# A change to a kernel

A Trainium2 kernel in raw Bass. Each change is traced through the code before it is run; then its result is given, and at the end why.

## The kernel

This version passes the check below. Parts that the changes do not touch are left out, as marked.

~~~python
import math
from contextlib import ExitStack
import concourse.bass as bass
from concourse import mybir
F32 = mybir.dt.float32
I32 = mybir.dt.int32
BF16 = mybir.dt.bfloat16
ALU = mybir.AluOpType
ACT = mybir.ActivationFunctionType
AX_X = mybir.AxisListType.X
P = 128
N = 3125
D = 256
DE = 64
E = 50000
NT = -(-N // P)
NTAIL = N - (NT - 1) * P
NPAD = NT * P
GE = 7
EG = -(-E // (GE * P))
ET = EG * GE
# ... lines 22 to 37 left out
GT = 5
NG = NT // GT
# ... lines 40 to 49 left out
class Chain:
    def __init__(self, eng, sem, base=0):
        self.eng, self.sem, self.base, self.n = eng, sem, base, 0
    def did(self, ins):
        ins.then_inc(self.sem, 1)
        self.n += 1
    def settle(self):
        self.eng.wait_ge(self.sem, self.base + self.n)
    def step(self, ins):
        self.did(ins)
        self.settle()
class Memory:
    def __init__(self, nc, ctx, tag):
        self.nc, self.ctx, self.tag, self.sems = nc, ctx, tag, []
    def sb(self, name, shape, dt=F32):
        return self.ctx.enter_context(self.nc.sbuf_tensor(f"{self.tag}_{name}", shape, dt))
    def ps(self, name, shape, dt=F32):
        return self.ctx.enter_context(self.nc.psum_tensor(f"{self.tag}_{name}", shape, dt))
    def sem(self, name):
        if not self.sems:
            self.ctx.callback(self.release)
        self.sems.append(self.nc.alloc_semaphore(f"{self.tag}_{name}"))
        return self.sems[-1]
    def release(self):
        self.nc.clear_and_free_semaphores(self.sems)
        self.nc.all_engine_barrier(sem_only=True)
def row(v):
    return v.rearrange("(a n) -> a n", a=1).to_broadcast([P, v.shape[0]])
def at(buf, start, size):
    return buf[:, bass.ds(start, size)]
def refine(c, r, x, tmp):
    dve = c.eng
    c.step(dve.tensor_tensor(tmp[:, :], r[:, :], r[:, :], ALU.mult))
    c.step(dve.tensor_tensor(tmp[:, :], tmp[:, :], x[:, :], ALU.mult))
    c.step(dve.tensor_scalar(tmp[:, :], tmp[:, :], -0.5, 1.5, ALU.mult, ALU.add))
    c.step(dve.tensor_tensor(r[:, :], r[:, :], tmp[:, :], ALU.mult))
# ... lines 86 to 90 left out
        self.ident = m.sb("ident", [P, P])
        self.before = m.sb("before", [P, P])
        self.ones = m.sb("ones", [P, P])
        self.valid = m.sb("valid", [P, NT])
        self.part = m.sb("part", [P, 1])
# ... lines 96 to 118 left out
        def _(act):
            for to, of in pieces:
                act.dma_start(to, of).then_inc(loaded, 16)
# ... lines 122 to 135 left out
def layer_norm(nc, tag, src, dst, gamma=None, beta=None, add=None, table=None, scale=None, sumsq=None, eps=1e-5,
               src_loaded=None, table_stored=None, out=None, edge_sums=None, groups=(), measured=None):
    with ExitStack() as ctx:
        m = Memory(nc, ctx, tag)
        stats = m.sb("stats", [P, NT * 6]) if measured is None else measured
        mean, var, tmp, rstd = (m.sb(n, [P, NT]) for n in ("mean", "var", "tmp", "rstd"))
# ... lines 142 to 144 left out
        chain, var_ready, root_ready = m.sem("chain"), m.sem("var_ready"), m.sem("root_ready")
# ... lines 146 to 149 left out
            gamma_row, beta_row = m.sb("gamma_row", [P, D]), m.sb("beta_row", [P, D])
            shift = m.sb("shift", [P, NT])
            beside = spread(groups, NG)
            affine_loaded, shift_ready, normed = m.sem("affine_loaded"), m.sem("shift_ready"), m.sem("normed")
            add_ready, group_ready, stored = m.sem("add_ready"), m.sem("group_ready"), m.sem("stored")
        block = ctx.enter_context(nc.Block())
        st = stats[:, :].rearrange("p (i s) -> p i s", s=6)
# ... lines 157 to 210 left out
            def _(pe):
                for e in groups:
                    edge_sums.products(pe, e)
            if add is None:
                @block.gpsimd
                def _(pool):
                    for e in range(groups[0] + 2, min(groups[-1] + 3, EG)):
                        edge_sums.gather(pool, e)
# ... lines 219 to 221 left out
            def _(pool):
                pool.wait_ge(affine_loaded, 32)
                for g in range(NG):
                    for e in beside[g]:
                        if e + 2 < EG:
                            edge_sums.gather(pool, e + 2)
                    x = add[:, g * GT * D:(g + 1) * GT * D].rearrange("p (n d) -> p n d", d=D)
                    pool.tensor_tensor(x, x, beta_row[:, :].unsqueeze(1).to_broadcast([P, GT, D]), ALU.add)\
                        .then_inc(add_ready, 1)
# ... lines 231 to 307 left out
        self.step = m.sb("step", [P, EG])
# ... lines 309 to 316 left out
        first = m.sb("first", [P, P])
        base, fits, pads, row_f = m.sb("base", [P, EG]), m.sb("fits", [P, ET]), m.sb("pads", [P, ET]), m.sb("row_f", [P, EG])
# ... lines 319 to 327 left out
        loaded, made, chain = m.sem("loaded"), m.sem("made"), m.sem("chain")
        floated, based, counted, totalled = m.sem("floated"), m.sem("based"), m.sem("counted"), m.sem("totalled")
        hot, summed, root, rooted = m.sem("hot"), m.sem("summed"), m.sem("root"), m.sem("rooted")
        split, joined, tail_cleared = m.sem("split"), m.sem("joined"), m.sem("tail_cleared")
        block = ctx.enter_context(nc.Block())
        @block.sync
        def _(sp):
            for to, of in ((self.src, src), (dst_i, dst), (self.weight, weight)):
                sp.dma_start(to[:, :], of).then_inc(loaded, 16)
            x, X, x_loaded = self.nodes
            load_nodes(sp, x, X, tail_cleared, x_loaded)
        @block.gpsimd
        def _(pool):
            pool.iota(self.node[:, :], pattern=[[1, P]], base=0, channel_multiplier=0,
                      allow_small_or_imprecise_dtypes=True).then_inc(made, 1)
            pool.iota(self.apart[:, :], pattern=[[-1, P]], base=0, channel_multiplier=1,
                      allow_small_or_imprecise_dtypes=True).then_inc(made, 1)
            pool.iota(digit[:, :], pattern=[[1, LOW], [0, HB]], base=0, channel_multiplier=0,
                      allow_small_or_imprecise_dtypes=True).then_inc(made, 1)
            pool.affine_select(out=first[:, :], in_=const.ones[:, :], compare_op=ALU.is_ge, fill=0.0,
                               base=0, pattern=[[0, P]], channel_multiplier=-1).then_inc(made, 1)
# ... lines 349 to 403 left out
        def _(act):
            act.wait_ge(loaded, 48)
            for sums, cleared in self.fills:
                clear_sums(act, const, sums, cleared)
            rows, cleared = self.unused
            for r in rows:
                clear_unused(act, const, r, cleared)
            act.wait_ge(root, 1)
            act.activation(root_of[:, :], degree[:, :], ACT.Sqrt).then_inc(rooted, 1)
# ... lines 413 to 440 left out
def sum_strays(nc, tag, edges, table, sums, cleared, width, weighted, edge_rows=None):
# ... lines 442 to 448 left out
        ready, indexed, gathered, featured, marked, used, added, taken, asked, stored, fitting, begun = (
            m.sem(n) for n in ("ready", "indexed", "gathered", "featured", "marked", "used", "added", "taken", "asked",
                               "stored", "fitting", "begun"))
        block = ctx.enter_context(nc.Block())
# ... lines 453 to 455 left out
        def _(pool):
            with pool.If(strays(pool) <= 0):
                pool.sem_inc(fitting, 1)
            with pool.Else():
                pool.iota(columns[:, :], pattern=[[1, NT * P]], base=0, channel_multiplier=0,
                          allow_small_or_imprecise_dtypes=True).then_inc(ready, 1)
                pool.wait_ge(ready, 2)
                with pool.Fori(0, ET) as t:
                    pool.wait_ge(indexed, t + 1)
                    pool.sem_inc(asked, 1)
                    pool.indirect_dma_start(out=message[:, 0:D], out_offset=None, in_=table,
                                            in_offset=bass.IndirectOffsetOnAxis(ap=index[:, 0:1], axis=0)).then_inc(gathered, 16)
        @block.scalar
        def _(act):
            with act.If(strays(act) <= 0):
                act.sem_inc(fitting, 1)
            with act.Else():
                with act.Fori(0, ET) as t:
                    act.wait_ge(taken, t + 1)
                    act.copy(index[:, 0:1], edges.src[:, bass.ds(t, 1)]).then_inc(indexed, 1)
# ... lines 476 to 534 left out
    def __init__(self, nc, ctx, tag, edges, table, sums, cleared, width, weighted, edge_rows=None):
        sum_strays(nc, tag, edges, table, sums, cleared, width, weighted, edge_rows)
        m = Memory(nc, ctx, tag)
        self.edges, self.table, self.sums, self.cleared = edges, table, sums, cleared
# ... lines 539 to 541 left out
        self.shift = m.sb("shift", [P, RING * P])
# ... lines 543 to 545 left out
        self.counting, self.marked, self.shifted, self.used, self.moved, self.stored, self.asked = (
            m.sem(n) for n in ("counting", "marked", "shifted", "used", "moved", "stored", "asked"))
# ... lines 548 to 628 left out
    def finish(self, sp):
        sp.wait_ge(self.stored, EG * 16)
# ... lines 631 to 633 left out
        norm, inv, short, sq, poly, up, down, tmp = (
            m.sb(n, [P, NT]) for n in ("norm", "inv", "short", "sq", "poly", "up", "down", "tmp"))
        chain, floored, rooted, argued, logged = (m.sem(n) for n in ("chain", "floored", "rooted", "argued", "logged"))
        block = ctx.enter_context(nc.Block())
        @block.gpsimd
        def _(pool):
            edge_sums.gather(pool, 0)
# ... lines 641 to 670 left out
        def _(act):
            act.wait_ge(floored, 1)
            act.activation(norm[:, :], sq[:, :], ACT.Sqrt).then_inc(rooted, 1)
            act.wait_ge(argued, 1)
            for x in (up, down):
                act.activation(x[:, :], x[:, :], ACT.Ln).then_inc(logged, 1)
# ... lines 677 to 683 left out
        rows = m.sb("rows", [P, GT * D])
# ... lines 685 to 687 left out
        loaded, scaled, turning, kept, made, stored = (
            m.sem(n) for n in ("loaded", "scaled", "turning", "kept", "made", "stored"))
        block = ctx.enter_context(nc.Block())
        beside = spread(groups, 3 * NG)
        @block.gpsimd
        def _(pool):
            for g in range(groups[0] + 1, groups[-1] + 2):
                edge_sums.gather(pool, g)
        @block.sync
        def _(sp):
            sp.dma_start(weight[:, :], w).then_inc(loaded, 16)
            edge_sums.feed(sp, groups)
# ... lines 700 to 767 left out
def mixer(nc, const, YT, stats, gamma, beta, FT, sumsq, w_dw, w_pw, w_res, b_res, edge_sums, groups, load_more):
    with ExitStack() as ctx:
# ... lines 770 to 772 left out
        mean, var, root, tmp, bn_scale, bn_shift = (m.sb(n, [P, CH0]) for n in ("mean", "var", "root", "tmp", "bn_scale", "bn_shift"))
# ... lines 774 to 786 left out
        loaded, cleared, chain, dwed, act_chain = (m.sem(n) for n in ("loaded", "cleared", "chain", "dwed", "act_chain"))
# ... lines 788 to 794 left out
        block = ctx.enter_context(nc.Block())
# ... lines 796 to 819 left out
        def _(pool):
            for g in range(groups[0] + 1, EG):
                edge_sums.gather(pool, g)
        @block.vector
        def _(dve):
            c = Chain(dve, chain)
            ts, tt, stt = dve.tensor_scalar, dve.tensor_tensor, dve.scalar_tensor_tensor
# ... lines 827 to 845 left out
            def normed(g):
# ... lines 847 to 861 left out
            def scales(n, k):
# ... lines 863 to 913 left out
        def _(act):
# ... lines 915 to 917 left out
            def normed(g):
# ... lines 919 to 924 left out
            def norm(n, k):
# ... lines 926 to 930 left out
                c.did(act.activation(norms[:, 2 * k + 1:2 * k + 2], sums[:, 2 * k + 1:2 * k + 2], ACT.Sqrt,
                                     bias=sums[:, 2 * k:2 * k + 1]))
# ... lines 933 to 1012 left out
def graph_rows(nc, const, sums, X, FT, sumsq, g_w, g_b, w_loaded, stats):
    AW = D + DE + 1
    with ExitStack() as ctx:
# ... lines 1016 to 1019 left out
        deg, root, norm_in, ntmp = (m.sb(n, [P, NT]) for n in ("deg", "root", "norm_in", "ntmp"))
        sq, norm, inv, tmp = (m.sb(n, [P, NT]) for n in ("sq", "norm", "inv", "tmp"))
        p_turn, p_out = ([m.ps(f"{n}{k}", [P, 512]) for k in range(2)] for n in ("p_turn", "p_out"))
        chain, deg_ready, deg_rooted = (m.sem(n) for n in ("chain", "deg_ready", "deg_rooted"))
        loaded = [m.sem(f"loaded{g}") for g in range(NG)]
        floored, rooted, known, tanhed, inv_ready = (m.sem(n) for n in ("floored", "rooted", "known", "tanhed", "inv_ready"))
        filled = m.sem("filled")
        bent, summed = m.sem("bent"), m.sem("summed")
        turned, kept, made, taken, outed = (m.sem(n) for n in ("turned", "kept", "made", "taken", "outed"))
        block = ctx.enter_context(nc.Block())
        counts = acc[:, :].rearrange("p (i a) -> p i a", a=AW)[:, :, AW - 1]
        @block.sync
        def _(sp):
            for g in range(NG):
                sp.dma_start(acc[:, g * GT * AW:(g + 1) * GT * AW].rearrange("p (i a) -> p i a", a=AW),
                             sums[g * GT * P:(g + 1) * GT * P, :].rearrange("(i p) a -> p i a", p=P)).then_inc(loaded[g], 16)
        @block.gpsimd
        def _(pool):
            for g in range(NG):
                pool.wait_ge(bent, (g + 1) * GT)
                x = X[:, g * GT * D:(g + 1) * GT * D]
                pool.tensor_tensor(x, x, FT[:, g * GT * D:(g + 1) * GT * D], ALU.add).then_inc(summed, 1)
# ... lines 1042 to 1066 left out
        def _(dve):
            c = Chain(dve, chain)
            ts, tt, stt = dve.tensor_scalar, dve.tensor_tensor, dve.scalar_tensor_tensor
# ... lines 1070 to 1142 left out
def keys_and_values(nc, const, XN, XNT, kv, kw, weights_loaded, kv_bias, edge_sums, groups):
    with ExitStack() as ctx:
# ... lines 1145 to 1148 left out
        loaded, chain, turned, kept, kv_made, cut, exped, k_ready, summed = (
            m.sem(n) for n in ("loaded", "chain", "turned", "kept", "kv_made", "cut", "exped", "k_ready", "summed"))
        block = ctx.enter_context(nc.Block())
# ... lines 1152 to 1155 left out
        def _(sp):
            sp.dma_start(kb[:, :], row(kv_bias)).then_inc(loaded, 16)
            edge_sums.feed(sp, groups)
        @block.gpsimd
        def _(pool):
            for e in range(0, groups[-1] + 2):
                edge_sums.gather(pool, e)
        @block.vector
        def _(dve):
            c = Chain(dve, chain)
            ts, tt, stt = dve.tensor_scalar, dve.tensor_tensor, dve.scalar_tensor_tensor
# ... lines 1167 to 1194 left out
        def _(act):
            def keep(n):
                act.wait_ge(turned, n + 1)
                act.copy(halves(XNT[:, :])[:, :, n * P:(n + 1) * P], halves(p_x[n % 2][:, 0:D])).then_inc(kept, 1)
            keep(0)
            for i in range(NT):
                if i + 1 < NT:
                    keep(i + 1)
                for e in beside[i]:
                    edge_sums.move(act, e)
                act.wait_ge(cut, i + 1)
                act.activation(neg[i % 2][:, :], neg[i % 2][:, :], ACT.Exp).then_inc(exped, 1)
# ... lines 1207 to 1242 left out
def attend(nc, const, XN, XNT, kv, q_w, q_bias, o_w, o_bias, stats, edge_sums, groups):
    HW = P + HEADS // 2
    with ExitStack() as ctx:
# ... lines 1246 to 1253 left out
        loaded, chain, q_made, cut, exped, q_ready, summed, o_ready, turned, kept, made, taken, headed = (
            m.sem(n) for n in ("loaded", "chain", "q_made", "cut", "exped", "q_ready", "summed", "o_ready", "turned",
                               "kept", "made", "taken", "headed"))
        block = ctx.enter_context(nc.Block())
# ... lines 1258 to 1260 left out
        def _(sp):
            sp.dma_start(qw[:, :], q_w).then_inc(loaded, 16)
            sp.dma_start(qb[:, :], q_bias).then_inc(loaded, 16)
            sp.dma_start(ow[:, :], o_w).then_inc(loaded, 16)
            sp.dma_start(ob[:, :], row(o_bias)).then_inc(loaded, 16)
            edge_sums.feed(sp, groups)
        @block.gpsimd
        def _(pool):
            for e in range(groups[0] + 1, groups[-1] + 2):
                edge_sums.gather(pool, e)
        @block.vector
        def _(dve):
# ... lines 1273 to 1296 left out
            def quotient(i):
                k = i % 2
                dve.wait_ge(summed, i + 1)
# ... lines 1300 to 1304 left out
                for h in range(2):
                    last = tt(o[k][:, h * P:(h + 1) * P].rearrange("p (h e) -> p h e", e=32),
# ... lines 1307 to 1310 left out
                last.then_inc(o_ready, 1)
# ... lines 1312 to 1354 left out
        def _(pe):
# ... lines 1356 to 1365 left out
            def attended(i):
# ... lines 1367 to 1373 left out
                mm.then_inc(summed, 1)
# ... lines 1375 to 1402 left out
def feed_forward(nc, const, XN, X, w1_, w2_, b1, b2, norm_in, norm_out, measured, edge_sums, groups):
    M = FF // P
    with ExitStack() as ctx:
        m = Memory(nc, ctx, "ff")
        b1_, b2_ = m.sb("b1", [P, M]), m.sb("b2", [P, D])
        gamma, beta = ([m.sb(f"{n}{k}", [P, D]) for k in range(2)] for n in ("gamma", "beta"))
        stats = [measured, m.sb("stats", [P, NT * 6])]
        mean, var, root, rstd, shift = ([m.sb(f"{n}{k}", [P, NT]) for k in range(2)] for n in ("mean", "var", "root", "rstd", "shift"))
# ... lines 1411 to 1414 left out
        loaded, chain, turned, kept, h_made, h_ready, made, taken = (
            m.sem(n) for n in ("loaded", "chain", "turned", "kept", "h_made", "h_ready", "made", "taken"))
        rows_loaded, rows_ready = m.sem("rows_loaded"), m.sem("rows_ready")
        var_ready, root_ready, shift_ready, normed = ([m.sem(f"{n}{k}") for k in range(2)] for n in (
            "var_ready", "root_ready", "shift_ready", "normed"))
        block = ctx.enter_context(nc.Block())
        ahead, beside = groups[:FF_AHEAD], spread(groups[FF_AHEAD:], NG * (M // 2 + 1))
        def share(g, part):
            return beside[g * (M // 2 + 1) + part]
        @block.sync
        def _(sp):
            for k, (g_, n_) in enumerate((norm_in, norm_out)):
                sp.dma_start(gamma[k][:, :], row(g_)).then_inc(rows_loaded, 16)
                sp.dma_start(beta[k][:, :], row(n_)).then_inc(rows_loaded, 16)
            sp.dma_start(b1_[:, :], b1).then_inc(loaded, 16)
            sp.dma_start(b2_[:, :], row(b2)).then_inc(loaded, 16)
            edge_sums.feed(sp, groups)
            edge_sums.finish(sp)
        @block.gpsimd
        def _(pool):
            for e in range(groups[0] + 1, EG):
                edge_sums.gather(pool, e)
        @block.vector
        def _(dve):
            c = Chain(dve, chain)
            ts, tt, stt = dve.tensor_scalar, dve.tensor_tensor, dve.scalar_tensor_tensor
            def scales(k, a, b, n):
                st = stats[k][:, :].rearrange("p (i s) -> p i s", s=6)[:, a:b, :]
                mean_, var_, root_, rstd_, shift_ = (x[k][:, a:b] for x in (mean, var, root, rstd, shift))
# ... lines 1444 to 1449 left out
                ts(var_, var_, 1e-5, None, ALU.add).then_inc(var_ready[k], 1)
                dve.wait_ge(root_ready[k], n + 1)
                c.step(dve.reciprocal(rstd_, root_))
                refine(c, rstd_, var_, root_)
                stt(out=shift_, in0=mean_, scalar=-1.0, in1=rstd_, op0=ALU.mult, op1=ALU.mult).then_inc(shift_ready[k], 1)
            def group(b, g):
                return b[:, g * GT * D:(g + 1) * GT * D].rearrange("p (n d) -> p n d", d=D)
            def over(r):
                return r[:, :].unsqueeze(1).to_broadcast([P, GT, D])
            def norm_before(g):
                dve.wait_ge(normed[0], (g + 1) * GT)
                y = group(XN, g)
                c.step(tt(y, y, over(gamma[0]), ALU.mult))
                tt(y, y, over(beta[0]), ALU.add).then_inc(rows_ready, 1)
            def norm_behind(g):
                dve.wait_ge(normed[1], (g + 1) * GT)
# ... lines 1466 to 1503 left out
        def _(act):
# ... lines 1505 to 1511 left out
            def roots(k, a, b, n):
                act.wait_ge(var_ready[k], n + 1)
                act.activation(root[k][:, a:b], var[k][:, a:b], ACT.Sqrt).then_inc(root_ready[k], 1)
            def norm(k, g):
                for i in range(g * GT, (g + 1) * GT):
                    x = XN[:, i * D:(i + 1) * D]
                    act.activation(x, x, ACT.Identity, scale=rstd[k][:, i:i + 1], bias=shift[k][:, i:i + 1]).then_inc(normed[k], 1)
            def hidden(g):
                if g:
                    act.wait_ge(made, g * GT)
                for q in range(M):
                    act.wait_ge(h_made, g * M + q + 1)
                    act.activation(hT[:, q * GN:(q + 1) * GN].rearrange("p (h n) -> p h n", h=2),
                                   p_h[q % 2][:, :].rearrange("p (h n) -> p h n", h=2)[:, :, 0:GH], ACT.Relu,
                                   bias=b1_[:, q:q + 1]).then_inc(h_ready, 1)
# ... lines 1527 to 1533 left out
                    if q == 4 and g:
                        act.wait_ge(shift_ready[1], g)
                        norm(1, g - 1)
            roots(0, 0, NT, 0)
            act.wait_ge(shift_ready[0], 1)
# ... lines 1539 to 1551 left out
            act.wait_ge(shift_ready[1], NG)
# ... lines 1553 to 1597 left out
def neighbour_rows(nc, const, sums, table, XNT, X, gw, g_bias, stats):
    spans = ((0, 5), (5, 10), (10, 15), (15, 20), (20, 23), (23, 25))
    with ExitStack() as ctx:
# ... lines 1601 to 1605 left out
        inv, tmp, sq = m.sb("inv", [P, NT]), m.sb("tmp", [P, NT]), m.sb("sq", [P, NT])
        p_t = [m.ps(f"p_t{k}", [P, 512]) for k in range(2)]
        p_o = [m.ps(f"p_o{k}", [P, 3 * 512]) for k in range(2)]
        loaded = [m.sem(f"loaded{g}") for g in range(NG)]
        chain, staged, turned, kept, made, taken, bent, squared, floored, rooted, known, scaled, added = (
            m.sem(n) for n in ("chain", "staged", "turned", "kept", "made", "taken", "bent", "squared", "floored", "rooted",
                               "known", "scaled", "added"))
        gb_loaded = m.sem("gb_loaded")
        block = ctx.enter_context(nc.Block())
# ... lines 1615 to 1617 left out
        def _(sp):
            for g in range(NG):
                sp.dma_start(rows_of(acc, g), sums[g * GT * P:(g + 1) * GT * P, :].rearrange("(i p) d -> p i d", p=P))\
                    .then_inc(loaded[g], 16)
            for to, k in ((gb, 0), (gb2, 1)):
                sp.dma_start(to[:, :], row(g_bias[k, :])).then_inc(gb_loaded, 16)
        @block.scalar
        def _(act):
# ... lines 1626 to 1637 left out
            def root(s):
                a, b = spans[s]
                act.wait_ge(floored, s + 1)
                act.activation(tmp[:, a:b], sq[:, a:b], ACT.Sqrt).then_inc(rooted, 1)
            def scale(s):
                act.wait_ge(known, s + 1)
                for i in range(*spans[s]):
                    y = acc[:, i * D:(i + 1) * D]
                    act.activation(y, y, ACT.Copy, scale=inv[:, i:i + 1]).then_inc(scaled, 1)
# ... lines 1647 to 1664 left out
        def _(pool):
            for s, (a, b) in enumerate(spans[:-2]):
                pool.wait_ge(scaled, b)
                x = X[:, a * D:b * D]
                pool.tensor_tensor(x, x, acc[:, a * D:b * D], ALU.add).then_inc(added, 1)
        @block.vector
        def _(dve):
            c = Chain(dve, chain)
            ts, tt, stt = dve.tensor_scalar, dve.tensor_tensor, dve.scalar_tensor_tensor
            def stage(g):
                dve.wait_ge(loaded[g], 32)
                u, a = (t[:, g * GT * D:(g + 1) * GT * D] for t in (xn, acc))
                stt(out=u, in0=u, scalar=1.0, in1=a, op0=ALU.add, op1=ALU.mult).then_inc(staged, 1)
            def bend(s):
# ... lines 1679 to 1682 left out
                tt(nb.rearrange("p (i d) -> p i d", d=D), p_o[s % 2][:, 0:(b - a) * D].rearrange("p (i d) -> p i d", d=D),
                   gb[:, :].unsqueeze(1).to_broadcast([P, b - a, D]), ALU.add).then_inc(taken, 1)
                dve.wait_ge(taken, s + 1)
                stt(out=nb, in0=nb, scalar=0.2, in1=nb, op0=ALU.mult, op1=ALU.max).then_inc(bent, 1)
            def scales(s):
                a, b = spans[s]
                dve.wait_ge(squared, b)
                c.step(ts(sq[:, a:b], sumsq[:, a:b], 1e-24, None, ALU.max))
                dve.sem_inc(floored, 1)
                dve.wait_ge(rooted, s + 1)
                c.step(dve.reciprocal(inv[:, a:b], tmp[:, a:b]))
                refine_columns(c, inv, sq, tmp, a, b)
                dve.sem_inc(known, 1)
            def finish(s):
                a, b = spans[s]
                if s < len(spans) - 2:
                    dve.wait_ge(added, s + 1)
                else:
                    dve.wait_ge(scaled, b)
                    x = X[:, a * D:b * D]
                    c.step(tt(x, x, acc[:, a * D:b * D], ALU.add))
                for i in range(a, b):
                    dve.bn_stats(stats[:, i * 6:(i + 1) * 6], X[:, i * D:(i + 1) * D])
# ... lines 1706 to 1721 left out
        def _(pe):
            def turn(i):
# ... lines 1724 to 1726 left out
                for h in range(2):
                    x = i * D + h * P
                    mm = pe.transpose(p_t[i % 2][:, h * P:(h + 1) * P], xn[:, x:x + P], const.ident[:, :])
# ... lines 1730 to 1732 left out
            for s, (a, b) in enumerate(spans):
                if s > 1:
                    pe.wait_ge(taken, s - 1)
                for i in range(a, b):
                    to = p_o[s % 2][:, (i - a) * D:(i - a + 1) * D]
                    for h in range(2):
                        x = h * NPAD + i * P
# ... lines 1740 to 1742 left out
                        mm = pe.matmul(to, uT[i % 3][:, h * P:(h + 1) * P],
                                       gw[:, (2 + h) * D:(3 + h) * D], start=False, stop=(h == 1))
                    mm.then_inc(made, 1)
                    if i + 2 < NT:
                        turn(i + 2)
class Routing:
    def __init__(self, nc, ctx, tag, ne):
        m = Memory(nc, ctx, tag)
# ... lines 1751 to 1756 stand in the diff
        self.weight, self.bias_row = m.sb("weight", [P, 2 * ne]), m.sb("bias_row", [P, ne])
        self.loaded = m.sem("loaded")
    def start_weights(self, nc, w, bias):
        start_loads(nc, [(self.weight[:, :], w)] + ([] if bias is None else [(self.bias_row[:, :], row(bias))]), self.loaded)
    def route(self, nc, const, X, bias, table, measured=None, behind=((), None)):
        with ExitStack() as ctx:
            self.build(nc, Memory(nc, ctx, f"{self.tag}r"), ctx, const, X, bias, table, measured, behind)
    def gates(self, dve, c, asked, exped, biased):
        ts, tt, stt = dve.tensor_scalar, dve.tensor_tensor, dve.scalar_tensor_tensor
        three = lambda b: b[:, :].rearrange("p (i e) -> p i e", e=self.ne)
        first, second = self.first, self.second
        c.step(tt(second[:, :], second[:, :], first[:, :], ALU.subtract))
        if not biased:
            c.step(tt(three(self.logit), three(self.logit), first[:, :].unsqueeze(2).to_broadcast([P, NT, self.ne]), ALU.subtract))
        dve.sem_inc(asked, 1)
        dve.wait_ge(exped, 1)
        if biased:
            c.step(ts(first[:, :], second[:, :], 1.0, None, ALU.add))
            c.step(dve.reciprocal(self.gate[0][:, :], first[:, :]))
            c.step(tt(self.gate[1][:, :], second[:, :], self.gate[0][:, :], ALU.mult))
        else:
            total = self.gate[0]
            c.step(dve.tensor_reduce(total[:, :], three(self.logit), AX_X, ALU.add))
            c.step(dve.reciprocal(total[:, :], total[:, :]))
            c.step(tt(second[:, :], second[:, :], total[:, :], ALU.mult))
            c.step(stt(out=first[:, :], in0=total[:, :], scalar=1e-9, in1=second[:, :], op0=ALU.add, op1=ALU.add))
            c.step(dve.reciprocal(first[:, :], first[:, :]))
            c.step(tt(self.gate[1][:, :], second[:, :], first[:, :], ALU.mult))
            c.step(tt(self.gate[0][:, :], total[:, :], first[:, :], ALU.mult))
# ... lines 1786 to 1788 left out
            act.activation(self.logit[:, :], self.logit[:, :], ACT.Exp)
        act.activation(self.second[:, :], self.second[:, :], ACT.Exp).then_inc(exped, 1)
    def build(self, nc, m, ctx, const, X, bias, table, measured, behind):
        ne, tj = self.ne, self.tiles
        W, HT = NT * ne, (NT + 1) // 2
        NP = HT
        down_too = ne == E0
        weight, bias_row, loaded, logit, first, second = (
# ... lines 1797 to 1803 stand in the diff
        def in_rows(size, dt=F32):
            nonlocal taken_to
            taken_to, first_one = taken_to + (size if dt is F32 else size // 2), taken_to
            assert taken_to <= NT * D
            part = XN[:, first_one:taken_to]
            return part if dt is F32 else part.bitcast(dt)
        work, cand, pos, ends = (in_rows(W) for _ in range(4))
        hot = [in_rows(W) for _ in range(2)]
        pick, big, later = m.sb("pick", [P, NT]), m.sb("big", [P, 1]), m.sb("later", [P, 1])
        number, base, size, until = (m.sb(n, [P, ne]) for n in ("number", "base", "size", "until"))
# ... lines 1814 to 1825 left out
        p_t = [m.ps(f"p_t{k}", [P, 512]) for k in range(3)]
# ... lines 1827 to 1830 left out
        made_c, chain, var_ready, root_ready, tile_ready, stored = (
            m.sem(n) for n in ("made_c", "chain", "var_ready", "root_ready", "tile_ready", "stored"))
# ... lines 1833 to 1835 left out
        block = ctx.enter_context(nc.Block())
# ... lines 1837 to 1843 left out
        st = stats[:, :].rearrange("p (i s) -> p i s", s=6)
# ... lines 1845 to 1847 left out
        def _(pool):
            for to, pattern, start, step in (
                    (number[:, :], [[1, ne]], -64, 0), (code[:, :], [[1, 2 * NT]], 0, 0), (part_1[:, :], [[0, 1]], 1, 1)):
                pool.iota(to, pattern=pattern, base=start, channel_multiplier=step,
                          allow_small_or_imprecise_dtypes=True).then_inc(made_c, 1)
            if down_too:
                pool.wait_ge(stored, NG * 16)
                pool.wait_ge(back, NP)
            for to, size in ((lanes, P), (places, tj)):
                pool.iota(to[:, :], pattern=[[1, size], [0, HT]], base=0, channel_multiplier=0,
                          allow_small_or_imprecise_dtypes=True).then_inc(numbered_c, 1)
            pool.wait_ge(stored, NG * 16)
        @block.sync
        def _(sp):
            for g in range(NG):
                sp.wait_ge(tile_ready, (g + 1) * GT)
                sp.dma_start(table[g * GT * P:(g + 1) * GT * P, :].rearrange("(n p) d -> p n d", p=P),
                             XN[:, g * GT * D:(g + 1) * GT * D].rearrange("p (n d) -> p n d", d=D)).then_inc(stored, 16)
            parts, landed = behind
            if parts:
                sp.wait_ge(stored, NG * 16)
            for to, of in parts:
                sp.dma_start(to, of).then_inc(landed, 16)
        @block.vector
        def _(dve):
            c = Chain(dve, chain)
            ts, tt, stt = dve.tensor_scalar, dve.tensor_tensor, dve.scalar_tensor_tensor
# ... lines 1875 to 1885 left out
            ts(var[:, :], var[:, :], 1e-5, None, ALU.add).then_inc(var_ready, 1)
            dve.wait_ge(root_ready, 1)
            c.step(dve.reciprocal(rstd[:, :], tmp[:, :]))
            refine(c, rstd, var, tmp)
            for i in range(NT):
                ts(XN[:, i * D:(i + 1) * D], X[:, i * D:(i + 1) * D], mean[:, i:i + 1], rstd[:, i:i + 1],
                   ALU.subtract, ALU.mult).then_inc(tile_ready, 1)
            dve.wait_ge(back, NP)
            dve.wait_ge(made_c, 3)
            dve.wait_ge(stored, NG * 16)
# ... lines 1896 to 1968 left out
        def _(act):
# ... lines 1970 to 1982 left out
            act.wait_ge(var_ready, 1)
            act.activation(tmp[:, :], var[:, :], ACT.Sqrt).then_inc(root_ready, 1)
# ... lines 1985 to 1990 left out
        def _(pe):
# ... lines 1992 to 2013 left out
            pe.wait_ge(loaded, 16 if bias is None else 32)
# ... lines 2015 to 2027 left out
            pe.matmul(p_list, later[:, 0:1], const.ident[:, 0:tj + 2], start=True, stop=True).then_inc(named, 1)
# ... lines 2029 to 2040 left out
def gated_experts(nc, const, routing, rows_in, rows_out, up, up_loaded, down, down_loaded):
    with ExitStack() as ctx:
# ... lines 2043 to 2053 left out
        stored = [m.sem(f"stored{k}") for k in range(2)]
        asked, chain, asked_exp, exped = (m.sem(n) for n in ("asked", "chain", "asked_exp", "exped"))
        block = ctx.enter_context(nc.Block())
# ... lines 2057 to 2061 left out
        def _(pool):
# ... lines 2063 to 2071 left out
            def scatter(r):
                for k in range(2):
# ... lines 2074 to 2076 left out
                    pool.indirect_dma_start(
                        out=rows_out, out_offset=bass.IndirectOffsetOnAxis(ap=routing.row_at[:, j:j + 1], axis=0),
                        in_=y[:, k * D:(k + 1) * D], in_offset=None, bounds_check=2 * NPAD - 1,
                        oob_is_err=False).then_inc(stored[k], 16)
# ... lines 2081 to 2086 left out
            for k in range(2):
                pool.wait_ge(stored[k], steps * 16)
# ... lines 2089 to 2136 left out
        def _(act):
            with act.Fori(0, steps) as r:
                for k in range(2):
                    act.wait_ge(h_made, (r * 2 + k + 1) * 2)
                    act.wait_ge(h_ready, r * 2 + k)
                    act.activation(gate_h[:, 0:HM], p_h[k][:, 0:HM], ACT.Silu).then_inc(silued, 1)
                    act.activation(gate_h[0:HR, HM:HM + P], p_h[k][0:HR, 2 * HM:2 * HM + P], ACT.Silu).then_inc(silued, 1)
            routing.exponentials(act, asked_exp, exped, biased=False)
        @block.vector
        def _(dve):
# ... lines 2147 to 2152 left out
            def keep_y(r, k):
                dve.wait_ge(made, r * 2 + k + 1)
                dve.wait_ge(stored[k], r * 16)
# ... lines 2156 to 2181 left out
def relu_experts(nc, const, routing, rows_in, rows_out, up, up_loaded, b1, down, down_loaded, b2):
    HQ = H1 // P
    with ExitStack() as ctx:
# ... lines 2185 to 2190 left out
        loaded, x_turned, x_kept, up_copied, h_made, h_ready, made, kept = (
            m.sem(n) for n in ("loaded", "x_turned", "x_kept", "up_copied", "h_made", "h_ready", "made", "kept"))
        x_loaded = [m.sem(f"x_loaded{k}") for k in range(2)]
        stored = [m.sem(f"stored{k}") for k in range(2)]
        asked, chain, asked_exp, exped = (m.sem(n) for n in ("asked", "chain", "asked_exp", "exped"))
        block = ctx.enter_context(nc.Block())
# ... lines 2197 to 2200 left out
        def _(sp):
            sp.dma_start(up_b[:, :], b1).then_inc(loaded, 16)
            sp.dma_start(down_b[:, :], row(b2)).then_inc(loaded, 16)
        @block.gpsimd
        def _(pool):
# ... lines 2206 to 2214 left out
            def scatter(r):
                for k in range(2):
# ... lines 2217 to 2219 left out
                    pool.indirect_dma_start(
                        out=rows_out, out_offset=bass.IndirectOffsetOnAxis(ap=routing.row_at[:, j:j + 1], axis=0),
                        in_=y[:, k * D:(k + 1) * D], in_offset=None, bounds_check=2 * NPAD - 1,
                        oob_is_err=False).then_inc(stored[k], 16)
# ... lines 2224 to 2229 left out
            for k in range(2):
                pool.wait_ge(stored[k], steps * 16)
# ... lines 2232 to 2284 left out
        def _(dve):
            dve.wait_ge(loaded, 2 * 16)
            with dve.Fori(0, steps) as r:
# ... lines 2288 to 2295 left out
                for k in range(2):
                    dve.wait_ge(made, r * 2 + k + 1)
                    dve.wait_ge(stored[k], r * 16)
# ... lines 2299 to 2301 left out
def combine(nc, routing, rows, to, cleared, base=None):
    with ExitStack() as ctx:
        m = Memory(nc, ctx, "comb" if base is None else "comb1")
        got = [m.sb(f"got{k}", [P, 2 * GT * D]) for k in range(3)]
        based, taken, chain = m.sem("based"), m.sem("taken"), m.sem("chain")
        loaded = [m.sem(f"loaded{k}") for k in range(3)]
        block = ctx.enter_context(nc.Block())
        def load(eng, g, s):
            if g >= 3:
                eng.wait_ge(taken, g - 2)
            first = s * NPAD + g * GT * P
            eng.dma_start(got[g % 3][:, s * GT * D:(s + 1) * GT * D].rearrange("p (i d) -> p i d", d=D),
                          rows[first:first + GT * P, :].rearrange("(i p) d -> p i d", p=P)).then_inc(loaded[g % 3], 16)
        @block.sync
        def _(sp):
            if base is not None:
                for g in range(NG):
                    sp.dma_start(to[:, g * GT * D:(g + 1) * GT * D].rearrange("p (i d) -> p i d", d=D),
                                 base[g * GT * P:(g + 1) * GT * P, :].rearrange("(i p) d -> p i d", p=P)).then_inc(based, 16)
            sp.wait_ge(cleared, 64)
            for g in range(NG):
                load(sp, g, 0)
        @block.scalar
        def _(act):
            act.wait_ge(cleared, 64)
            for g in range(NG):
                load(act, g, 1)
        @block.vector
        def _(dve):
            c = Chain(dve, chain)
            if base is not None:
                dve.wait_ge(based, NG * 16)
            for g in range(NG):
                dve.wait_ge(loaded[g % 3], (g // 3 + 1) * 32)
                for s in range(2):
                    for n in range(GT):
                        i = g * GT + n
                        y = to[:, i * D:(i + 1) * D]
                        k = s * GT + n
                        c.did(dve.scalar_tensor_tensor(out=y, in0=got[g % 3][:, k * D:(k + 1) * D],
# ... lines 2342 to 2347 stand in the diff
    with ExitStack() as ctx:
        const = Constants(nc, ctx)
        m = Memory(nc, ctx, "main")
        X = m.sb("X", [P, NT * D])
        x_loaded = m.sem("x_loaded")
        norm_out, sumsq = m.sb("norm_out", [P, NT]), m.sb("sumsq", [P, NT])
        row_stats = m.sb("row_stats", [P, NT * 6])
        graph = ctx.enter_context(ExitStack())
        sums0 = nc.dram_tensor("sums0", [ROWS, D + DE + 1], F32).ap()
        sums1 = nc.dram_tensor("sums1", [ROWS, D], F32).ap()
        cleared = [m.sem(f"cleared{k}") for k in range(2)]
        table0, table1 = scratch("table0", NPAD), scratch("table1", NPAD)
        moe_in, moe_out = ([scratch(f"moe_{n}{k}", r) for k in range(2)] for n, r in (("in", NPAD), ("out", 2 * NPAD)))
        unused_cleared = m.sem("unused_cleared")
        edges = Edges(nc, graph, a["src"], a["dst"], a["edge_weight"], const, norm_out, a["x"], X, x_loaded,
                      ((sums0, cleared[0]), (sums1, cleared[1])), moe_out, unused_cleared)
        with ExitStack() as part:
            p = Memory(nc, part, "layer0")
            XN = p.sb("XN", [P, NT * D])
            layer_norm(nc, "ln0", X, XN, table=table0, scale=norm_out, sumsq=sumsq, src_loaded=x_loaded)
            YT, stats = p.sb("YT", [P, CH0 * NPAD]), p.sb("stats", [P, CH0 * NG * 12])
            g_w, g_b, g_loaded = p.sb("g_w", [P, 3 * D]), p.sb("g_b", [P, D]), p.sem("g_loaded")
            with ExitStack() as inner:
                scale = Memory(nc, inner, "mapping").sb("scale", [P, NT])
# ... lines 2372 to 2378 left out
        with ExitStack() as part:
            routing = Routing(nc, part, "route0", E0)
# ... lines 2381 to 2390 left out
        with ExitStack() as part:
            p = Memory(nc, part, "layer1")
            XN = p.sb("XN", [P, NT * D])
# ... lines 2394 to 2397 left out
            layer_norm(nc, "ln2", X, XN, table=table1)
            XNT, kv = p.sb("XNT", [P, 2 * NPAD]), p.sb("kv", [P, 2 * (P + 1)])
            with ExitStack() as inner:
                edge_sums = EdgeSums(nc, inner, "agg1", edges, table1, sums1, cleared[1], D, True)
# ... lines 2402 to 2404 left out
                feed_forward(nc, const, XN, X, w1, w2, a["m1_b1"], a["m1_b2"], (a["m1_g1"], a["m1_n1"]),
                             (a["m1_g2"], a["m1_n2"]), row_stats, edge_sums, beside[2])
            neighbour_rows(nc, const, sums1, table1, XNT, X, gw, a["g1_b"], row_stats)
        graph.close()
        with ExitStack() as part:
            routing = Routing(nc, part, "route1", E1)
            routing.start_weights(nc, a["f1_router"], a["f1_router_b"])
            with ExitStack() as held:
                p = Memory(nc, held, "moe1")
                up, up_loaded = p.sb("up", [P, E1 * 2 * H1]), p.sem("up_loaded")
                start_loads(nc, [(up[:, e * 2 * H1:(e + 4) * 2 * H1], a["f1_w1"][:, e * 2 * H1:(e + 4) * 2 * H1])
                                 for e in range(0, E1, 4)], up_loaded)
                down, down_loaded = p.sb("down", [P, E1 * 2 * H1]), p.sem("down_loaded")
                down_parts = [(down[:, e * 2 * H1:(e + 4) * 2 * H1], a["f1_w2"][:, e * 2 * H1:(e + 4) * 2 * H1])
                              for e in range(0, E1, 4)]
# ... lines 2420 to 2428 stand in the diff
def columns(v):
    return v.reshape(-1, P).T
def kernel(**inputs):
    import numpy as np
    import concourse.bacc as bacc
    from concourse.bass_utils import run_bass_kernel_spmd
    i = {k: np.asarray(v) for k, v in inputs.items()}
    def edge_columns(v, fill):
        return np.concatenate([v, np.full(EPAD - E, fill, v.dtype)]).reshape(ET, P).T
    spare = NPAD - 1
    first, second = (i[f"L0_ffn_{n}"].reshape(E0, H0, 2, P).transpose(3, 0, 2, 1) for n in ("w1", "w3"))
# ... lines 2440 to 2482 left out
~~~

## The check

Each version is built for the chip and then run in the instruction-level simulator with its race detector on. The run must end, and the outputs must be finite and agree with the reference within bounds. A version can fail by a data race, a semaphore race, a deadlock, NaN or inf, wrong values, a read of memory that it has not written, or a refusal by the build. The simulator fills memory that was never written with NaN and refuses most reads of bytes that still belong to an earlier tile.

## Change 1, to the kernel above

~~~diff
--- before.py
+++ after.py
@@ -1751,6 +1751,7 @@
         self.ne, self.tag = ne, tag
         self.tiles = -(-((2 * N + ne * (P - 1)) // P) // 2) * 2
         self.gate = [m.sb(f"gate{k}", [P, NT]) for k in range(2)]
+        self.mean, self.rstd = m.sb("mean", [P, NT]), m.sb("rstd", [P, NT])
         self.logit, self.first, self.second = m.sb("logit", [P, NT * ne]), m.sb("first", [P, NT]), m.sb("second", [P, NT])
         self.token_at, self.row_at = (m.sb(n, [P, self.tiles], I32) for n in ("token_at", "row_at"))
         self.expert = m.sb("expert", [1, self.tiles + 2], I32)
@@ -1797,7 +1798,8 @@
             self.weight, self.bias_row, self.loaded, self.logit, self.first, self.second)
         XN = m.sb("XN", [P, NT * D])
         stats = m.sb("stats", [P, NT * 6]) if measured is None else measured
-        mean, var, tmp, rstd = (m.sb(n, [P, NT]) for n in ("mean", "var", "tmp", "rstd"))
+        mean, rstd = self.mean, self.rstd
+        var, tmp = m.sb("var", [P, NT]), m.sb("tmp", [P, NT])
         turned = [m.sb(f"turned{k}", [P, 4 * P]) for k in range(2)]
         logitT = [m.sb(f"logitT{k}", [ne, 2 * P]) for k in range(2)]
         taken_to = 0
@@ -2342,6 +2344,143 @@
                                                        scalar=routing.gate[s][:, i:i + 1], in1=y, op0=ALU.mult, op1=ALU.add))
                     c.settle()
                 dve.sem_inc(taken, 1)
+def finish(nc, const, routing, rows, X, gamma, beta, out, cleared):
+    BANKS = 8
+    with ExitStack() as ctx:
+        m = Memory(nc, ctx, "last")
+        got = [m.sb(f"got{k}", [P, NT * D]) for k in range(2)]
+        share = [m.sb(f"share{k}", [P, NT * P]) for k in range(2)]
+        basis, Z = m.sb("basis", [P, NT * D]), m.sb("Z", [P, NT * D])
+        gamma_row, beta_row = m.sb("gamma_row", [P, D]), m.sb("beta_row", [P, D])
+        base_shift, stats = m.sb("base_shift", [P, NT]), m.sb("stats", [P, NT * 6])
+        mean, var, root, rstd, shift = (m.sb(n, [P, NT]) for n in ("mean", "var", "root", "rstd", "shift"))
+        p_s = [m.ps(f"p_s{k}", [P, 512]) for k in range(BANKS)]
+        affine_loaded, based, shared, added, summed = (
+            m.sem(n) for n in ("affine_loaded", "based", "shared", "added", "summed"))
+        loaded = [m.sem(f"loaded{g}") for g in range(NG)]
+        base_known, chain, var_ready, root_ready, shift_ready, normed, finished, stored = (
+            m.sem(n) for n in ("base_known", "chain", "var_ready", "root_ready", "shift_ready", "normed", "finished", "stored"))
+        shared_too = m.sem("shared_too")
+        block = ctx.enter_context(nc.Block())
+        def group(b, g):
+            return b[:, g * GT * D:(g + 1) * GT * D].rearrange("p (n d) -> p n d", d=D)
+        def tile(b, i):
+            return b[:, i * D:(i + 1) * D]
+        def total(i):
+            return p_s[i % BANKS][:, i // BANKS % 2 * D:(i // BANKS % 2 + 1) * D]
+        def load(eng, g, k):
+            first = k * NPAD + g * GT * P
+            eng.dma_start(group(got[k], g), rows[first:first + GT * P, :].rearrange("(i p) d -> p i d", p=P))\
+                .then_inc(loaded[g], 16)
+        @block.sync
+        def _(sp):
+            sp.wait_ge(cleared, 64)
+            load(sp, 0, 0)
+            sp.dma_start(beta_row[:, :], row(beta)).then_inc(affine_loaded, 16)
+            sp.dma_start(gamma_row[:, :], row(gamma)).then_inc(affine_loaded, 16)
+            for g in range(1, NG):
+                load(sp, g, 0)
+            for g in range(NG):
+                sp.wait_ge(finished, g + 1)
+                first, last = g * GT, min((g + 1) * GT, NT - 1)
+                sp.dma_start(out[first * P:last * P, :].rearrange("(i p) d -> p i d", p=P),
+                             Z[:, first * D:last * D].rearrange("p (i d) -> p i d", d=D)).then_inc(stored, 16)
+            sp.dma_start(out[(NT - 1) * P:N, :], Z[0:NTAIL, (NT - 1) * D:NT * D]).then_inc(stored, 16)
+            sp.wait_ge(stored, (NG + 1) * 16)
+        @block.gpsimd
+        def _(pool):
+            pool.wait_ge(affine_loaded, 32)
+            for g in range(NG):
+                x = group(X, g)
+                if g == 0:
+                    pool.wait_ge(based, GT)
+                else:
+                    pool.wait_ge(based, min((g + 1) * GT, NT))
+                pool.tensor_tensor(x, x, beta_row[:, :].unsqueeze(1).to_broadcast([P, GT, D]), ALU.add).then_inc(added, 1)
+        @block.scalar
+        def _(act):
+            def base(g):
+                for i in range(g * GT, (g + 1) * GT):
+                    act.activation(tile(basis, i), tile(X, i), ACT.Identity, scale=routing.rstd[:, i:i + 1],
+                                   bias=base_shift[:, i:i + 1]).then_inc(based, 1)
+            def shares(g):
+                for i in range(g * GT, (g + 1) * GT):
+                    act.activation(share[1][:, i * P:(i + 1) * P], const.ident[:, :], ACT.Copy,
+                                   scale=routing.gate[1][:, i:i + 1]).then_inc(shared_too, 1)
+            act.wait_ge(cleared, 64)
+            for g in range(NG):
+                load(act, g, 1)
+            act.wait_ge(base_known, 1)
+            for g in range(3):
+                base(g)
+                shares(g)
+            for g in range(NG):
+                act.wait_ge(var_ready, g + 1)
+                a, b = g * GT, (g + 1) * GT
+                act.activation(root[:, a:b], var[:, a:b], ACT.Sqrt).then_inc(root_ready, 1)
+                if g + 3 < NG:
+                    base(g + 3)
+                    shares(g + 3)
+                act.wait_ge(shift_ready, g + 1)
+                for i in range(a, b):
+                    act.activation(tile(Z, i), total(i), ACT.Identity, scale=rstd[:, i:i + 1],
+                                   bias=shift[:, i:i + 1]).then_inc(normed, 1)
+        @block.tensor
+        def _(pe):
+            def base(i):
+                pe.wait_ge(based, i + 1)
+                if i >= 2 * BANKS:
+                    pe.wait_ge(normed, i - 2 * BANKS + 1)
+                pe.matmul(total(i), const.ident[:, :], tile(basis, i), start=True, stop=False)
+            for i in range(BANKS - 1):
+                base(i)
+            for i in range(NT):
+                pe.wait_ge(loaded[i // GT], 32)
+                pe.wait_ge(shared, i + 1)
+                pe.wait_ge(shared_too, i + 1)
+                pe.matmul(total(i), share[0][:, i * P:(i + 1) * P], tile(got[0], i), start=False, stop=False)
+                pe.matmul(total(i), share[1][:, i * P:(i + 1) * P], tile(got[1], i), start=False, stop=True).then_inc(summed, 1)
+                if i + BANKS - 1 < NT:
+                    base(i + BANKS - 1)
+        @block.vector
+        def _(dve):
+            c = Chain(dve, chain)
+            ts, tt, stt = dve.tensor_scalar, dve.tensor_tensor, dve.scalar_tensor_tensor
+            def scales(g):
+                a, b = g * GT, (g + 1) * GT
+                st = stats[:, :].rearrange("p (i s) -> p i s", s=6)[:, a:b, :]
+                mean_, var_, root_, rstd_, shift_ = (x[:, a:b] for x in (mean, var, root, rstd, shift))
+                c.settle()
+                c.did(tt(mean_, st[:, :, 1], st[:, :, 4], ALU.add))
+                c.did(tt(var_, st[:, :, 2], st[:, :, 5], ALU.add))
+                c.step(tt(root_, st[:, :, 1], st[:, :, 4], ALU.subtract))
+                c.did(ts(mean_, mean_, 0.5, None, ALU.mult))
+                c.step(stt(out=root_, in0=root_, scalar=0.25, in1=root_, op0=ALU.mult, op1=ALU.mult))
+                c.step(stt(out=var_, in0=var_, scalar=1.0 / D, in1=root_, op0=ALU.mult, op1=ALU.add))
+                ts(var_, var_, 1e-5, None, ALU.add).then_inc(var_ready, 1)
+                if g:
+                    weigh(g - 1)
+                dve.wait_ge(root_ready, g + 1)
+                c.step(dve.reciprocal(rstd_, root_))
+                refine(c, rstd_, var_, root_)
+                stt(out=shift_, in0=mean_, scalar=-1.0, in1=rstd_, op0=ALU.mult, op1=ALU.mult).then_inc(shift_ready, 1)
+            def weigh(g):
+                dve.wait_ge(normed, (g + 1) * GT)
+                z = group(Z, g)
+                c.step(tt(z, z, gamma_row[:, :].unsqueeze(1).to_broadcast([P, GT, D]), ALU.mult))
+                dve.wait_ge(added, g + 1)
+                tt(z, z, group(X, g), ALU.add).then_inc(finished, 1)
+            stt(out=base_shift[:, :], in0=routing.mean[:, :], scalar=-1.0, in1=routing.rstd[:, :], op0=ALU.mult,
+                op1=ALU.mult).then_inc(base_known, 1)
+            for i in range(NT):
+                ts(share[0][:, i * P:(i + 1) * P], const.ident[:, :], routing.gate[0][:, i:i + 1], None, ALU.mult).then_inc(shared, 1)
+            dve.wait_ge(affine_loaded, 32)
+            for g in range(NG):
+                for i in range(g * GT, (g + 1) * GT):
+                    dve.wait_ge(summed, i + 1)
+                    c.did(dve.bn_stats(stats[:, i * 6:(i + 1) * 6], total(i)))
+                scales(g)
+            weigh(NG - 1)
 def build(nc, a, out):
     def scratch(name, rows):
         return nc.dram_tensor(name, [rows, D], F32).ap()
@@ -2420,9 +2559,7 @@
                 routing.route(nc, const, X, a["f1_router_b"], moe_in[1], row_stats,
                               behind=(down_parts, down_loaded))
                 relu_experts(nc, const, routing, moe_in[1], moe_out[1], up, up_loaded, a["f1_b1"], down, down_loaded, a["f1_b2"])
-            Y = Memory(nc, part, "last").sb("Y", [P, NT * D])
-            combine(nc, routing, moe_out[1], Y, unused_cleared, moe_in[1])
-            layer_norm(nc, "ln6", Y, X, a["f1_gamma"], a["f1_beta"], add=X, out=out)
+            finish(nc, const, routing, moe_out[1], X, a["f1_gamma"], a["f1_beta"], out, unused_cleared)
 def chunks(w):
     k, n = w.shape
     return w.reshape(k // P, P, n).transpose(1, 0, 2).reshape(P, -1)
~~~

### Trace

1. The diff, hunk by hunk.
 - `Routing.__init__`: new `self.mean`, `self.rstd`, [P, NT] fp32, 100 bytes per partition each.
 - `build` of `Routing`: `mean, rstd` now name those buffers; `var`, `tmp` stay local.
 - New `finish`: SBUF `got`, `share`, `basis`, `Z` and small buffers; PSUM `p_s`, 8 tensors [P, 512]; about 18 new semaphores; streams on all five engines.
 - Call site: `combine` plus `layer_norm` "ln6" give way to `finish`.

2. Routing hunks. `mean` and `rstd` are filled in `build`'s vector block and `rstd` passes through `refine`. They outlive `route` because they belong to `part`'s ExitStack. The first new reads are `base_shift` on DVE and `base(g)` on ACT, in a later block. Growth is 200 bytes, so no space sum is formed for the MoE phase, whose sizes are left out.

3. Space in `finish`. `got` is 51,200 bytes, `share` 25,600, `basis` 25,600, `Z` 25,600, `X` 25,600: 153,600, plus a few KiB of rows and statistics, well under about 208 KiB. `up` and `down` belong to `held`, which has closed. PSUM: eight [P, 512] fp32 tensors of 2 KiB fill all 8 banks, one bank each. No PSUM tensor is shown to be open at that point.

4. Is the arithmetic the old one? The old base was `moe_in[1]`, which holds (X − mean)·rstd. Now `basis` = rstd·X + (−mean·rstd). PE adds `ident`·basis, then diag(gate0)·got0 and diag(gate1)·got1; `Z` is rstd·total + shift, then gamma, then X + beta. The value is the same.
 A matmul mixes partitions, so a NaN in one row of `got` would spread as 0·NaN. Rows past 3125 are covered by the `cleared` wait of 64 on both loading queues; the body of `clear_unused` is left out. The old loads read these rows too.

5. Does POOL overwrite `X` before ACT has read it? For g=0 it waits `based` 5; for g=4, min(25, 25)=25. ACT alone increments `based`, in order. Closed. `weigh(g)` waits `added` g+1 before reading X.

6. Can the streams deadlock? ACT emits base and shares for groups 0–2, so `based` reaches 15.
 - First trips: PE issues base(0..6), then at i=0..7 base(7..14), needing at most 15.
 - i=8 issues base(15), needing `based` 16. ACT gives that after `var_ready` 1, which needs only `summed` 5.
 - i=9 issues base(16), needing `normed` 1, which follows `shift_ready` 1.
 - Middle: i=13 issues base(20), needing `based` 21, given after `var_ready` 2, that is `summed` 10, and `normed` 5.
 - Last: i=17 issues base(24), needing `normed` 9 and `based` 25; the latter is given by ACT at g=1, whose `var_ready` 2 needs `summed` 10.
 DVE's `weigh(g-1)` needs `normed` 5g, issued by ACT in the previous trip. No cycle.

7. Semaphore sums. `loaded[g]` gets 16 from SP and 16 from ACT and is awaited at 32; `affine_loaded` is awaited at its full 32; `stored` at 96. The others have one incrementing engine each. None can be met by a partial count.

8. DVE hazards. `scales` settles before it reads `stats`; `var_` written under `var_ready` is read by `refine` after `root_ready`, which implies it. `rstd_` settles before `shift_`. `z` in `weigh` is stepped before the add. These close.

9. Accumulation bits. `start=True` clears the whole bank's bits. base(j) goes into bank j % 8, beside tile j−8 in the other half. base(j) is issued after the matmuls of i=j−7, so tile j−8 has already ended with `stop=True`. The Trainium skill's PSUM page forbids two groups open in one bank and quadrant; that does not happen here.

10. Bytes of PSUM. Reuse of the same half is at distance 16, and base(i) waits `normed` i−15. ACT's read of tile i−16 follows `shift_ready`, which follows DVE's `bn_stats` of that tile. So same-byte reuse is ordered.

11. What of the other half of the same bank? The only wait in `base` on a reader of PSUM is:
 `if i >= 2 * BANKS: pe.wait_ge(normed, i - 2 * BANKS + 1)`.
 Take i=1: PE issues base(8) into bank 0, columns 256–511. `total(0)` is bank 0, columns 0–255, and DVE runs `bn_stats(..., total(0))` after `summed` 1. base(8) waits for `based` 9 only, already given by ACT's first groups. Nothing makes PE wait for that `bn_stats`, nor DVE for base(8). Likewise i=2: base(9) in bank 1 against `bn_stats` of tile 1.
 ACT's later read of `total(0)` after `shift_ready` 1 is also unordered with PE's share matmuls into tile 8 in bank 0.

12. Two readers too. After `scales(0)`, DVE goes on to `bn_stats` of tiles 5–9 while ACT reads tiles 0–4. Tile 8 is in bank 0 beside tile 0, tile 9 in bank 1 beside tile 1; no wait orders them.
 The Trainium skill's PSUM page states that two engines on the same bank and quadrant collide even at disjoint columns, reads against reads included, and that hardware does not arbitrate. All these accesses span 128 partitions, so every quadrant is shared.

13. Forecast. Values, waits, space and same-byte reuse hold up. What remains is steps 11 and 12: unordered accesses of PE, DVE and ACT to one bank, recurring at nearly every tile, first at bank 0 with tiles 0 and 8. The doubt is whether the detector compares banks or only bytes; by bytes the version would pass. A PSUM bank conflict is the expected first failure.

Verdict before the run: it fails with a data race (chance of passing: 36 in 100).

### Result

The version failed with a data race.

~~~text
PsumBankConflict: PSUM bank conflict (core 0): DVE READ(last_p_s0) and the earlier PE WRITE(last_p_s0) both use PSUM bank 0, partitions 0-31, and nothing orders them: the earlier instruction is PE instruction #5916 and engine DVE is only synchronized with PE instructions through #5912.
Prior Instruction I-19374 :  PE Matmult wait:S[last_based]>=9 out=[dt.float32@last_p_s0_set+256:[[512, 128], [1, 256]]] in=[dt.float32@last_basis_set+2048:[[6400, 128], [1, 256]], dt.float32@const_ident_set:[[128, 128], [1, 128]]] start_tensor_calc=True stop_tensor_calc=False tile_size=(128, 128) tile_position=(0, 0) 
Current Instruction I-19561 : DVE BNStats wait:S[last_summed]>=1 out=[dt.float32@last_stats_set:[[150, 128], [1, 6]]] in=[dt.float32@last_p_s0_set:[[512, 128], [1, 256]]]  update:S[last_chain]++1
~~~

## Trying a fix

Step 11 found this. PE #5916, waiting `last_based` >= 9, is `base(8)`: basis offset 2048, output `p_s0`+256. DVE's `BNStats`, waiting `last_summed` >= 1, reads `total(0)`; its PE knowledge ends at #5912. One live tile per bank also removes step 12.

~~~diff
--- before.py
+++ after.py
@@ -2347,4 +2347,5 @@
 def finish(nc, const, routing, rows, X, gamma, beta, out, cleared):
     BANKS = 8
+    AHEAD = BANKS - GT + 1
     with ExitStack() as ctx:
         m = Memory(nc, ctx, "last")
@@ -2368,5 +2369,5 @@
             return b[:, i * D:(i + 1) * D]
         def total(i):
-            return p_s[i % BANKS][:, i // BANKS % 2 * D:(i // BANKS % 2 + 1) * D]
+            return p_s[i % BANKS][:, 0:D]
         def load(eng, g, k):
             first = k * NPAD + g * GT * P
@@ -2430,8 +2431,8 @@
             def base(i):
                 pe.wait_ge(based, i + 1)
-                if i >= 2 * BANKS:
-                    pe.wait_ge(normed, i - 2 * BANKS + 1)
+                if i >= BANKS:
+                    pe.wait_ge(normed, i - BANKS + 1)
                 pe.matmul(total(i), const.ident[:, :], tile(basis, i), start=True, stop=False)
-            for i in range(BANKS - 1):
+            for i in range(AHEAD):
                 base(i)
             for i in range(NT):
@@ -2441,6 +2442,6 @@
                 pe.matmul(total(i), share[0][:, i * P:(i + 1) * P], tile(got[0], i), start=False, stop=False)
                 pe.matmul(total(i), share[1][:, i * P:(i + 1) * P], tile(got[1], i), start=False, stop=True).then_inc(summed, 1)
-                if i + BANKS - 1 < NT:
-                    base(i + BANKS - 1)
+                if i + AHEAD < NT:
+                    base(i + AHEAD)
         @block.vector
         def _(dve):
~~~

`base(j)` now waits `normed` j-7, after both readers of tile j-8. The added risk is deadlock: five tiles must be summed before any is normalised. With `AHEAD` 4, `base(8)` follows `summed` 5 and needs `normed` 1; `base(24)` follows `summed` 21 and needs `normed` 17, from group 3, complete at 20. No cycle or extra space appears. A hidden NaN in padding rows, spread by matmul, remains possible. Chance of passing: 88 in 100.

The patched version passed the check.

The run passed, so the simulator found no bank conflict, deadlock or bad value; it was not run on a chip. The patch cures the fault. It gives up the packing of two tiles in a bank and three tiles of PE's lead, 4 instead of 7. The first fill, base(4) to base(7), is also held back although those banks are still free. No run tested a hunk alone.

## Why change 1 failed

The deciding rule is in the message and on the Trainium skill's PSUM page: two engines may not be on one bank and quadrant at once, disjoint columns included.

Before the change, `combine` summed in SBUF with `scalar_tensor_tensor` on DVE, so these sums had no PSUM bank to share.

A chip would be harmed too when the accesses overlap (not run): that page reports an error status and mostly wrong data for colliding readers.

The trace in hindsight. The forecast of the trace was right. Step 11 decided it.

Step 9's "forbids two groups open in one bank and quadrant" overstates the page, which says they "cannot both use `first_mm`" and gives two idioms.

Step 13's doubt, bank or bytes, is settled: bank. Step 12's ACT–DVE pair, tiles 0 and 8, is unordered in the failing code, though the message does not name it. The patched version orders it, since base(8) waits for `normed` 1. Step 4 leaned on the left-out `clear_unused`; the passing run showed no NaN from those rows.

To carry over. When a change packs two tiles into one PSUM bank, check that each write into the bank is ordered, before or after, with the other half's readers on DVE and ACT wherever they share a quadrant, and that readers on different engines are ordered with each other too, not just reuse of the same bytes.
